# A change to a kernel

A Trainium2 kernel in raw Bass. Each change is traced through the code before it is run; then its result is given, and at the end why.

## The inputs

From the reference program:

~~~python
kernel_name = 'mk_xattn_seq_d2_seqx_r8_d480f5'
~~~

The reference program's inputs, by name, type and shape:

~~~text
x: float32 [8, 256, 128]
ctx_1024: float32 [8, 256, 128]
fside_1x16xSxS2_0: float32 [1, 16, 256, 256]
mask_BxSxS2_bk1: bool [8, 256, 256]
mask_BxSxS2_bk0: bool [8, 256, 256]
L0_xattn_attn_2d_bias: float32 [1, 16, 256, 256]
L0_xattn_sa_wq: float32 [128, 128]
L0_xattn_sa_bq: float32 [128]
L0_xattn_sa_wk: float32 [128, 128]
L0_xattn_sa_bk: float32 [128]
L0_xattn_sa_wv: float32 [128, 128]
L0_xattn_sa_bv: float32 [128]
L0_xattn_sa_wo: float32 [128, 128]
L0_xattn_sa_bo: float32 [128]
L0_xattn_sa_g: float32 [128]
L0_xattn_sa_b: float32 [128]
L0_xattn_ca_wq: float32 [128, 128]
L0_xattn_ca_bq: float32 [128]
L0_xattn_ca_wk: float32 [128, 128]
L0_xattn_ca_bk: float32 [128]
L0_xattn_ca_wv: float32 [128, 128]
L0_xattn_ca_bv: float32 [128]
L0_xattn_ca_wo: float32 [128, 128]
L0_xattn_ca_bo: float32 [128]
L0_xattn_ca_g: float32 [128]
L0_xattn_ca_b: float32 [128]
L0_xattn_ff_w1: float32 [128, 512]
L0_xattn_ff_b1: float32 [512]
L0_xattn_ff_w2: float32 [512, 128]
L0_xattn_ff_b2: float32 [128]
L0_xattn_ff_g: float32 [128]
L0_xattn_ff_b: float32 [128]
L1_xattn_qn_w: float32 [128]
L1_xattn_qn_b: float32 [128]
L1_xattn_cn_w: float32 [128]
L1_xattn_cn_b: float32 [128]
L1_xattn_n2_w: float32 [128]
L1_xattn_n2_b: float32 [128]
L1_xattn_q_w: float32 [128, 128]
L1_xattn_kv_w: float32 [128, 256]
L1_xattn_proj_w: float32 [128, 128]
L1_xattn_proj_b: float32 [128]
L1_xattn_fc1_w: float32 [128, 512]
L1_xattn_fc1_b: float32 [512]
L1_xattn_fc2_w: float32 [512, 128]
L1_xattn_fc2_b: float32 [128]
~~~

## The kernel

This version passes the check below. Parts that the changes do not touch are left out, as marked.

~~~python
import concourse.bass as bass
from concourse import mybir
from contextlib import ExitStack
B, S, D, H, F = 8, 256, 128, 16, 512
P = 128
HD = D // H
NT = S // P
HG = 4
NG = H // HG
PARTS = 4
EPS = 1e-5
MASKED = -2.0 ** 100
SCALE = {"A": float(D) ** -0.5, "C": float(D) ** -0.5, "L": float(HD) ** -0.5}
WEIGHTS = ["Aq", "Ak", "Av", "Cq", "Ck", "Cv", "Ao", "Co", "Lq", "Lk", "Lv", "Lo"]
W_FF = {"w1": 12 * D, "w2": 12 * D + F, "fc1": 12 * D + 2 * F, "fc2": 12 * D + 3 * F}
W_COLS = 12 * D + 4 * F
COLUMN = {"Aq": 0, "Ak": 1, "Cq": 2, "Ck": 3, "b1": 4, "fc1_b": 8}
N_COLUMN = 12
VECTORS = ["Av_b", "Cv_b", "Ao_b", "Co_b", "Lo_b", "ln_A_g", "ln_A_b", "ln_C_g", "ln_C_b", "ln_F_g", "ln_F_b",
           "ln_Q_g", "ln_Q_b", "ln_K_g", "ln_K_b", "ln_N_g", "ln_N_b", "ff_b2", "fc2_b"]
LEAD_S, LEAD_M, LEAD_E = 4, 3, 2
S_BANKS, T_BANKS = 3, 2
N_SCORES, N_PROBS = 4, 3
COPY_ON_DVE = (1, 3)
STEPS = {
    "first": {2: [("qk", "C", 1, 0)], 3: [("split", "C", 1, 0)], 4: [("v", "C", 1, 0)], 6: [("sel", "C", 1, 0)],
              7: [("sel", "C", 1, 1)], 8: [("sel", "C", 1, 2)], 9: [("sel", "C", 1, 3)], 12: [("fin", "A", 1, 0)]},
    "C": {0: [("qk", "A", 1, 0)], 1: [("split", "A", 1, 0)], 2: [("v", "A", 1, 0)], 4: [("fin", "A", 0, 1)],
          5: [("sel", "A", 1, 0)], 6: [("oT", "A", 0, 0)], 7: [("sel", "A", 1, 1)], 8: [("oproj", "A", 0, 0)],
          9: [("sel", "A", 1, 2)], 10: [("sel", "A", 1, 3)], 12: [("fin", "C", 0, 0), ("maskA", "A", 1, 0)]},
    "L": {0: [("qk", "C", 1, 0)], 1: [("split", "C", 1, 0)], 2: [("v", "C", 1, 0)], 4: [("fin", "C", 0, 1)],
          5: [("sel", "C", 1, 0)], 6: [("oT", "C", 0, 0), ("resA", "A", 1, 0)], 7: [("sel", "C", 1, 1)],
          8: [("oproj", "C", 0, 0)], 9: [("sel", "C", 1, 2)], 10: [("sel", "C", 1, 3)], 11: [("ffT", "F", 0, 0)],
          12: [("fin", "L", -1, 0)], 13: [("ff1", "F", 0, 0)], 14: [("ff1", "F", 0, 1)]},
    "A": {0: [("ff2", "F", 0, 0)], 1: [("lnK", "K", 0, 0)], 3: [("lnQ", "Q", 0, 0)], 4: [("fin", "L", -1, 1)],
          6: [("oT", "L", -1, 0)], 7: [("lT", "L", 0, 0)], 8: [("oproj", "L", -1, 0)], 9: [("qk", "L", 0, 0)],
          10: [("split", "L", 0, 0), ("v", "L", 0, 0), ("resL", "L", 0, 0)], 12: [("fin", "A", 1, 0), ("maskL", "L", 0, 0)],
          11: [("sel", "L", 0, 0)], 13: [("sel", "L", 0, 1)], 14: [("sel", "L", 0, 2)], 15: [("sel", "L", 0, 3)]},
}
def both(more):
    table = {h: list(use) for h, use in more.items()}
    for n, kind in enumerate("LA"):
        for h in range(H):
            for use in STEPS[kind].get(h, []):
                if use[0] not in ("fin", "oT", "oproj", "resL", "maskL") or use[1] == "C":
                    table.setdefault(min((n * H + h + 2) // 2, H - 1), []).append(use)
    return table
# ... lines 48 to 52 left out
TICK_AT = {1: 0, 2: 1, 3: 2, 5: 3, 7: 4, 9: 5, 11: 6, 13: 7, 14: 8, 15: 9}
CROWDED = ("start", "end")
NO_PSUM = ("maskA", "maskL", "resA", "resL", "lnK", "lnQ", "split")
PREPARE = [("qk", 0), ("split", 0), ("v", 0), ("sel", 0), ("sel", 1), ("sel", 2), ("sel", 3)]
def stages(kind, i, h):
    known = isinstance(i, int)
    return [(s, j, i + d, p) for s, j, d, p in STEPS[kind].get(h, []) if not known or 0 <= i + d < B]
def number_stage_banks():
    found, before = {}, [0, 0]
    def segment(uses):
        for n, use in enumerate(uses):
            found[use] = (n % 2, before[n % 2])
            before[n % 2] += 1
    def of(kind, i):
        return [u for h in range(H) for u in stages(kind, i, h) if u[0] not in NO_PSUM]
    segment([(s, "A", 0, p) for s, p in PREPARE if s not in NO_PSUM] + of("first", -1) + of("C", 0) + of("start", 0))
    for i in range(1, B - 1):
        segment(of("C", i) + of("L", i) + of("A", i))
    segment(of("C", B - 1) + of("end", B - 1) + of("last", B - 1) + of("drain", B - 1))
    return found
USES = number_stage_banks()
def two_layers(nc: bass.Bass, t_x, t_xT, t_c, t_cT, t_mask_a, t_mask_l, t_bias_a, t_bias_c, t_weights, t_columns,
               t_vectors, t_select, t_identity, t_out):
    f32, f32r, bf16, u8 = mybir.dt.float32, mybir.dt.float32r, mybir.dt.bfloat16, mybir.dt.uint8
    ALU, ACT = mybir.AluOpType, mybir.ActivationFunctionType
    with ExitStack() as ctx:
        def sb(name, shape, dt=f32):
            return ctx.enter_context(nc.sbuf_tensor(name, shape, dt))
        def bank(name):
            return ctx.enter_context(nc.psum_tensor(name, [P, 512], f32))
        def sem(name):
            return ctx.enter_context(nc.semaphore(name))
        bias = {"A": sb("bias_a", [P, H, NT, S]), "C": sb("bias_c", [P, H, NT, S])}
        q_stack = {j: sb(f"q_stack_{j}", [P, NG, S], f32r) for j in "ACL"}
        k_stack = {j: sb(f"k_stack_{j}", [P, NG, S], f32r) for j in "ACL"}
        values = {j: sb(f"values_{j}", [P, NT, H, HD + 1]) for j in "ACL"}
        neg_scores = sb("neg_scores", [P, N_SCORES, NT, S])
        neg_max_a = sb("neg_max_a", [P, NT, H])
        neg_max_cl = sb("neg_max_cl", [P, NT, H])
        probs = sb("probs", [P, N_PROBS, NT, S])
        probsT = sb("probsT", [P, 2, HG, NT, S])
# ... lines 94 to 96 left out
        attended = {j: sb(f"attended_{j}", [P, NT, D]) for j in "ACL"}
        attendedT = sb("attendedT", [P, S])
        qk_plain = sb("qk_plain", [P, 2, S])
        qk_high = sb("qk_high", [P, 2, S], f32r)
        qk_low = sb("qk_low", [P, 2, S], f32r)
        weights = sb("weights", [P, W_COLS])
        columns = sb("columns", [P, N_COLUMN])
        vectors = sb("vectors", [P, len(VECTORS), D])
        select = sb("select", [P, PARTS, NG, P], f32r)
        identity = sb("identity", [P, P])
        identity16 = sb("identity16", [P, P], bf16)
        xT, cT = sb("xT", [P, S]), sb("cT", [P, S])
# ... lines 109 to 112 left out
        residual = {j: sb(f"residual_{j}", [P, NT, D]) for j in "ACL"}
# ... lines 114 to 120 left out
        ffT = sb("ffT", [P, S])
# ... lines 122 to 124 left out
        def vec(name):
            return vectors[:, VECTORS.index(name), :]
        def vec2(name):
            return vectors[:, VECTORS.index(name):VECTORS.index(name) + 1, :].broadcast_to([P, NT, D])
        def weight(name):
            n = WEIGHTS.index(name)
            return weights[:, n * D:(n + 1) * D]
# ... lines 132 to 135 left out
        scores_ready = sem("scores_ready")
# ... lines 137 to 141 left out
        heads_ready = sem("heads_ready")
# ... lines 143 to 146 left out
        split_done = {j: sem(f"split_done_{j}") for j in "ACL"}
# ... lines 148 to 157 left out
        constants = sem("constants")
        late_weights = sem("late_weights")
        const_steps = sem("const_steps")
        pads_ready = sem("pads_ready")
        halves_ready = sem("halves_ready")
        bias_in = {j: [sem(f"bias_in_{j}{g}") for g in range(NG)] for j in "AC"}
        load = {n: sem(f"load_{n}") for n in ("xT", "cT", "x", "c", "mask_a", "mask_l")}
        stored = sem("stored")
        LN_STEPS = {k: 3 * NT + (2 if k == "F" else 1) for k in "ACFQK"} | {"N": 4 * NT + 1}
        LN_PARTS = {k: 4 if k == "A" else 3 for k in "ACFQK"} | {"N": 2}
        def wait(eng, semaphore, value):
            if not isinstance(value, int) or value > 0:
                eng.wait_ge(semaphore, value)
        def settle(eng, value):
            if not isinstance(value, int):
                eng.nop(nofuse=True)
        OFFSET = {(s, j, p): d for kind in "CLA" for u in STEPS[kind].values() for s, j, d, p in u}
        def normalised(eng, k, b, plus=0):
            wait(eng, ln_done[k], b * LN_PARTS[k] + (3 + plus))
# ... lines 177 to 183 left out
        def stage_taken(eng, stage, job, b, part):
            at, before = use_of(stage, job, b, part)
            wait(eng, stage_read[at], before + 1)
        def stage_full(eng, stage, job, b, part):
            at, before = use_of(stage, job, b, part)
            wait(eng, stage_filled[at], before + 1)
            return stage_bank[at], stage_read[at]
        def stage_free(eng, stage, job, b, part):
            at, before = use_of(stage, job, b, part)
            wait(eng, stage_read[at], before)
            return stage_bank[at], stage_filled[at]
        PER = 3 * H
        def times(t, per=1, plus=0):
            i, c = t
            return i * (PER * per) + (c * per + plus)
        def copies(t, on_dve):
            i, c = t
            mine = [h for h in range(HG) if (h in COPY_ON_DVE) == on_dve]
            return i * (PER // HG * len(mine)) + (c // HG * len(mine) + sum(h <= c % HG for h in mine))
        def group(t):
            i, c = t
            return i * (PER // HG) + c // HG
        def fins_before(t):
            i, c = t
            return i * (PER // (H // 2)) + c // (H // 2)
        def later(t, n):
            return t[0], t[1] + n
        def run_jobs(eng, warm, step, tick):
            def slot(kind, i, job, b, t0, prev, nxt):
                for h in range(H):
                    step(h, kind, i, job, b, t0, prev, nxt)
            warm("A", 0, (0, 0))
            slot("first", -1, "A", 0, (0, 0), None, ("C", 0, (0, 16)))
            slot("C", 0, "C", 0, (0, H), ("A", 0, (0, 0)), ("A", 1, (0, 2 * H)))
            slot("start", 0, "A", 1, (0, 2 * H), ("C", 0, (0, H)), ("C", 1, (1, 0)))
            with eng.Fori(1, B - 1) as i:
                slot("C", i, "C", i, (i, 0), ("A", i, (i, -H)), ("L", i - 1, (i, H)))
                slot("L", i, "L", i - 1, (i, H), ("C", i, (i, 0)), ("A", i + 1, (i, 2 * H)))
                slot("A", i, "A", i + 1, (i, 2 * H), ("L", i - 1, (i, H)), ("C", i + 1, (i, 3 * H)))
            z = B - 1
            slot("C", z, "C", z, (z, 0), ("A", z, (z, -H)), ("L", z - 1, (z, H)))
            slot("end", z, "L", z - 1, (z, H), ("C", z, (z, 0)), None)
            warm("L", z, (z, 2 * H))
            slot("last", z, "L", z, (z, 2 * H), ("L", z - 1, (z, H)), None)
            for h in range(H):
                step(h, "drain", z, None, 0, None, ("L", z, (z, 2 * H)), None)
                if h in TICK_AT:
                    tick(TICK_AT[h])
# ... lines 232 to 239 left out
        def own(job, b):
            return "A" if job == "L" and isinstance(b, int) and b == B - 1 else job
# ... lines 242 to 245 left out
        block = ctx.enter_context(nc.Block())
        @block.sync
        def _(sp):
            for_w = weights[:, 0:6 * D]
            sp.dma_start(xT[:], t_xT[0]).then_inc(load["xT"], 16)
            sp.dma_start(for_w, t_weights[:, 0:6 * D]).then_inc(constants, 16)
            sp.dma_start(columns[:], t_columns).then_inc(constants, 16)
            sp.dma_start(probsT[:, 0, :, :, :].rearrange("p a b c -> p (a b c)"), t_select).then_inc(constants, 16)
            sp.dma_start(identity[:], t_identity).then_inc(constants, 16)
            sp.dma_start(vectors[:], t_vectors.rearrange("(a n) d -> a n d", a=1)
                         .broadcast_to([P, len(VECTORS), D])).then_inc(constants, 16)
            sp.dma_start(mask_a8[:], t_mask_a[0].rearrange("(t p) k -> p t k", p=P)).then_inc(load["mask_a"], 16)
            sp.dma_start(cT[:], t_cT[0]).then_inc(load["cT"], 16)
            for j, source in (("A", t_bias_a), ("C", t_bias_c)):
                for g in range(NG):
                    for h in range(g * HG, g * HG + HG):
                        sp.dma_start(bias[j][:, h, :, :], source[h].rearrange("(t p) k -> p t k", p=P))\
                            .then_inc(bias_in[j][g], 16)
                if j == "A":
                    sp.dma_start(x_tok[:], t_x[0].rearrange("(t p) d -> p t d", p=P)).then_inc(load["x"], 16)
                    sp.dma_start(weights[:, 6 * D:], t_weights[:, 6 * D:]).then_inc(late_weights, 16)
            def load_batch(i, more):
                if more:
                    wait(sp, split_done["C"], i * 2 + 2)
                    settle(sp, i)
                    sp.dma_start(xT[:], t_xT[i + 1]).then_inc(load["xT"], 16)
                    wait(sp, mask_ready["A"], i + 1)
                    settle(sp, i)
                    sp.dma_start(mask_a8[:], t_mask_a[i + 1].rearrange("(t p) k -> p t k", p=P))\
                        .then_inc(load["mask_a"], 16)
                    wait(sp, res_ready["A"], i + 1)
                    settle(sp, i)
                    sp.dma_start(x_tok[:], t_x[i + 1].rearrange("(t p) d -> p t d", p=P)).then_inc(load["x"], 16)
                    wait(sp, heads_ready, group((i, 0) if not isinstance(i, int) or i > 0 else (0, H)) + 1)
                    settle(sp, i)
                    sp.dma_start(cT[:], t_cT[i + 1]).then_inc(load["cT"], 16)
                wait(sp, ln_steps["K"], i * LN_STEPS["K"])
                settle(sp, i)
                sp.dma_start(c_tok[:], t_c[i].rearrange("(t p) d -> p t d", p=P)).then_inc(load["c"], 16)
                wait(sp, mask_ready["L"], i * 1)
                settle(sp, i)
                sp.dma_start(mask_l8[:], t_mask_l[i].rearrange("(t p) k -> p t k", p=P)).then_inc(load["mask_l"], 16)
            load_batch(0, True)
            with sp.Fori(1, B - 1) as i:
                load_batch(i, True)
            load_batch(B - 1, False)
            with sp.Fori(0, B) as b:
                sp.wait_ge(results_ready, b + 1)
                settle(sp, b)
                sp.dma_start(t_out[b].rearrange("(t p) d -> p t d", p=P), x2[:, b, :, :]).then_inc(stored, 16)
            sp.wait_ge(stored, B * 16)
        @block.tensor
        def _(pe):
            def scores(job, b, h, t):
                g, j = h // HG, h % HG
                out = score_bank[t[1] % S_BANKS]
                if h == 0 and isinstance(b, int):
                    stage_taken(pe, "v", job, b, 0)
                    for n in range(4):
                        stage_taken(pe, "sel", job, b, n)
                if h == 0 and job == "A":
                    wait(pe, mask_ready["A"], b + 1)
                wait(pe, maxima_ready, times(t, NT, -NT * (S_BANKS - 1)))
                if job == "A":
                    pe.matmul(out[:], identity16[:], mask_a[:].rearrange("p t k -> p (t k)"), start=True, stop=False,
                              skip_group_check=True)
                for qt in range(NT):
                    last = pe.matmul(out[:, qt * S:(qt + 1) * S],
                                     q_stack[own(job, b)][32 * j:32 * j + 32, g, qt * P:(qt + 1) * P],
                                     k_stack[own(job, b)][32 * j:32 * j + 32, g, :], start=job != "A", stop=True,
                                     skip_group_check=True)
                last.then_inc(scores_ready, 1)
            def turn(h, t):
                out = turn_bank[h % T_BANKS]
                before = later(t, -T_BANKS)
                wait(pe, copied_dve if before[1] % HG in COPY_ON_DVE else copied_act,
                     copies(before, before[1] % HG in COPY_ON_DVE))
                wait(pe, exps_ready, times(t, NT, NT))
                for qt in range(NT):
                    for kt in range(NT):
                        last = pe.transpose(out[:, kt * S + qt * P:kt * S + (qt + 1) * P],
                                            probs[:, t[1] % N_PROBS, qt, kt * P:(kt + 1) * P], identity[:])
                last.then_inc(turned, 1)
# ... lines 329 to 339 left out
            def dense(use, t_fin):
# ... lines 341 to 353 left out
                elif stage == "qk":
                    source = "xT" if job == "A" else "cT"
                    wait(pe, load[source], b * 16 + 16)
                elif stage == "sel":
                    wait(pe, split_done[job], b * 2 + 2)
                elif stage == "v" and job == "L":
                    stage_taken(pe, "lT", job, b, 0)
                elif stage == "lT":
# ... lines 362 to 386 left out
                    k_in = {"A": xT[:], "C": cT[:], "L": lT[:, 1, :]}[job]
                    pe.matmul(out[:, 0:S], weight(job + "q"), q_in, start=True, stop=True)
                    last = pe.matmul(out[:, S:2 * S], weight(job + "k"), k_in, start=True, stop=True)
                elif stage == "sel":
                    side = part // 2
                    for n in range(2):
                        g = part % 2 * 2 + n
                        pe.matmul(out[:, n * S:(n + 1) * S], select[:, 2 * side, g, :], qk_high[:, side, :],
                                  start=True, stop=False)
                        last = pe.matmul(out[:, n * S:(n + 1) * S], select[:, 2 * side + 1, g, :],
                                         qk_low[:, side, :], start=False, stop=True)
                elif stage == "v":
                    source = {"A": xT[:], "C": cT[:], "L": lT[:, 1, :]}[job]
                    for kt in range(NT):
# ... lines 401 to 427 left out
            def warm(job, b, t0):
                for h in range(LEAD_S):
                    scores(job, b, h, later(t0, h))
# ... lines 431 to 443 left out
            def feed_forward(b, part):
                if part == 0:
                    pe.wait_ge(ln_steps["N"], (b + 1) * LN_STEPS["N"])
                    wait(pe, rows_copied, b)
                    for qt in range(NT):
                        last = pe.transpose(score_bank[0][:, qt * P:(qt + 1) * P], normed["A"][:, qt, :], identity[:])
                    last.then_inc(rows_turned, 1)
                elif part == 1:
                    pe.wait_ge(rows_copied, b + 1)
                    for n in range(2):
                        wait(pe, gelus_ready, b * 2 + (n - 1))
                        hidden(turn_bank[n], "fc1", n).then_inc(hidden_ready, 1)
                else:
                    pe.wait_ge(gelus_ready, b * 2 + 2)
                    wait(pe, results_ready, b)
                    from_hidden(score_bank[1], "fc2", b % 2).then_inc(out_ready, 1)
            def tick(k):
                for part in range(3):
                    if 0 <= k - part < B:
                        feed_forward(k - part, part)
            pe.wait_ge(constants, 5 * 16)
            pe.wait_ge(const_steps, 5)
            pe.wait_ge(pads_ready, 3)
            for stage, part in PREPARE:
                dense((stage, "A", 0, part), None)
            run_jobs(pe, warm, step, tick)
        @block.vector
        def _(dve):
# ... lines 472 to 492 left out
            def layer_norm(k, b, source, first=0):
                done, n = ln_steps[k], b * LN_STEPS[k] + first
                for qt in range(NT):
                    dve.bn_stats(out=stats[k][:, qt, :], in_=source(qt)).then_inc(done, 1)
                for qt in range(NT):
                    dve.wait_ge(done, n + 1 + qt)
                    settle(dve, b)
                    dve.bn_aggr(out=mean_var[k][:, qt, :], in_=stats[k][:, qt, :]).then_inc(done, 1)
                dve.wait_ge(done, n + 2 * NT)
                dve.tensor_scalar(mean_var[k][:, :, 1], mean_var[k][:, :, 1], EPS, None, ALU.add).then_inc(done, 1)
                to = normed["A"] if k == "N" else normed[k]
                for qt in range(NT):
                    dve.scalar_tensor_tensor(out=to[:, qt, :], in0=source(qt), scalar=mean_var[k][:, qt, 0:1],
                                             in1=vec(f"ln_{k}_g"), op0=ALU.subtract, op1=ALU.mult).then_inc(done, 1)
            def dense(use, t_fin):
# ... lines 508 to 525 left out
                elif stage == "oproj":
# ... lines 527 to 530 left out
                        dve.tensor_tensor(x2[:, b, :, :], rows, residual["L"][:], op=ALU.add).then_inc(read, 1)
                    else:
                        if job == "A":
                            wait(dve, res_ready["A"], b + 1)
                        else:
                            normalised(dve, "A", b, 1)
                        dve.tensor_tensor(summed[:], rows, residual[job][:], op=ALU.add).then_inc(read, 1)
                        stage_taken(dve, *use)
                        layer_norm(job, b, lambda qt: summed[:, qt, :])
                elif stage == "split":
                    stage_taken(dve, "qk", job, b, 0)
                    dve.tensor_copy(qk_high[:], qk_plain[:]).then_inc(split_done[job], 1)
                    dve.wait_ge(split_done[job], b * 2 + 1)
                    dve.tensor_tensor(qk_low[:], qk_plain[:], qk_high[:].bitcast(f32), op=ALU.subtract)\
                        .then_inc(split_done[job], 1)
                elif stage == "sel" and part % 2 == 1:
                    source, read = stage_full(dve, *use)
                    to = (q_stack if part // 2 == 0 else k_stack)[own(job, b)]
                    dve.tensor_copy(to[:, 2:4, :].rearrange("p g s -> p (g s)"), source[:]).then_inc(read, 1)
                elif stage == "v" and job != "L":
                    source, read = stage_full(dve, *use)
                    dve.tensor_tensor(values[own(job, b)][:, :, :, 0:HD],
                                      source[:, 0:NT * D].rearrange("p (t h c) -> p t h c", t=NT, h=H),
                                      vec2(job + "v_b").rearrange("p t (h c) -> p t h c", h=H), op=ALU.add)\
                        .then_inc(read, 1)
                elif stage == "ff2":
                    source, read = stage_full(dve, *use)
# ... lines 558 to 561 left out
                    dve.scalar_tensor_tensor(out=summed[:], in0=ff_out[:], scalar=0.0, in1=normed["C"][:],
                                             op0=ALU.max, op1=ALU.add).then_inc(ln_steps["F"], 1)
# ... lines 564 to 572 left out
            def warm(job, b, t0):
                for h in range(LEAD_M):
                    maximum(job, b, h, later(t0, h))
# ... lines 576 to 585 left out
            def norm_rows(b):
                stage_taken(dve, "oproj", "L", b, 0)
                wait(dve, rows_turned, b)
                layer_norm("N", b, lambda qt: x2[:, b, qt, :])
                dve.wait_ge(ln_done["N"], b * LN_PARTS["N"] + 1)
                for qt in range(NT):
                    dve.wait_ge(ln_steps["N"], b * LN_STEPS["N"] + (2 * NT + 2 + qt))
                    dve.scalar_tensor_tensor(out=normed["A"][:, qt, :], in0=normed["A"][:, qt, :],
                                             scalar=rstd["N"][:, qt:qt + 1], in1=vec("ln_N_b"), op0=ALU.mult,
                                             op1=ALU.add).then_inc(ln_steps["N"], 1)
            def add_result(b):
                dve.wait_ge(ln_done["N"], b * LN_PARTS["N"] + 2)
                dve.wait_ge(out_ready, b + 1)
                dve.tensor_tensor(x2[:, b, :, :], score_bank[1][:, 0:NT * D].rearrange("p (t d) -> p t d", t=NT),
                                  x2[:, b, :, :], op=ALU.add).then_inc(results_ready, 1)
# ... lines 601 to 604 left out
                    norm_rows(k + 1)
                if 0 <= k - 2 < B:
                    add_result(k - 2)
            dve.wait_ge(constants, 5 * 16)
            dve.tensor_copy(select[:].rearrange("p a g c -> p (a g c)"),
                            probsT[:, 0, :, :, :].rearrange("p a b c -> p (a b c)")).then_inc(const_steps, 1)
            dve.tensor_copy(identity16[:], identity[:]).then_inc(const_steps, 1)
            dve.memset(head_bank[:], 0.0).then_inc(const_steps, 1)
            for job in "AC":
                at = COLUMN[job + "q"]
                dve.tensor_scalar(columns[:, at:at + 1], columns[:, at:at + 1], SCALE[job], None, ALU.mult)\
                    .then_inc(const_steps, 1)
            for stage, part in PREPARE:
                dense((stage, "A", 0, part), None)
            run_jobs(dve, warm, step, tick)
        @block.scalar
        def _(act):
            def exponentials(h, t, job):
                least = neg_max_a if job == "A" else neg_max_cl
                wait(act, turned, times(t, 1, 1 - N_PROBS))
                for qt in range(NT):
                    wait(act, maxima_ready, times(t, NT, qt + 1))
# ... lines 627 to 638 left out
            def dense(use):
                stage, job, b, part = use
                if stage == "qk":
                    source, read = stage_full(act, *use)
                    if job == "L":
                        act.activation(qk_plain[:, 0, :], source[:, 0:S], ACT.Copy, scale=SCALE[job])
                        act.activation(qk_plain[:, 1, :], source[:, S:2 * S], ACT.Copy).then_inc(read, 1)
                    else:
                        at = COLUMN[job + "q"]
                        act.activation(qk_plain[:, 0, :], source[:, 0:S], ACT.Identity, bias=columns[:, at:at + 1],
                                       scale=SCALE[job])
                        act.activation(qk_plain[:, 1, :], source[:, S:2 * S], ACT.Identity,
                                       bias=columns[:, at + 1:at + 2]).then_inc(read, 1)
                elif stage == "sel" and part % 2 == 0:
                    source, read = stage_full(act, *use)
                    to = (q_stack if part // 2 == 0 else k_stack)[own(job, b)]
                    act.activation(to[:, 0:2, :].rearrange("p g s -> p (g s)"), source[:], ACT.Copy).then_inc(read, 1)
                elif stage == "v" and job == "L":
                    source, read = stage_full(act, *use)
                    act.activation(values[own(job, b)][:, :, :, 0:HD],
                                   source[:, 0:NT * D].rearrange("p (t h c) -> p t h c", t=NT, h=H), ACT.Copy)\
                        .then_inc(read, 1)
                elif stage in ("oT", "ffT"):
                    source, read = stage_full(act, *use)
                    act.activation((attendedT if stage == "oT" else ffT)[:], source[:, 0:S], ACT.Copy).then_inc(read, 1)
                elif stage == "lT":
                    source, read = stage_full(act, *use)
                    act.activation(lT[:].rearrange("p a s -> p (a s)"), source[:], ACT.Copy).then_inc(read, 1)
                elif stage == "ff1":
                    source, read = stage_full(act, *use)
                    hidden(source, part, ACT.Relu, "b1", 0).then_inc(read, 1)
# ... lines 670 to 676 left out
            def warm(job, b, t0):
                for h in range(LEAD_E):
                    exponentials(h, later(t0, h), job)
# ... lines 680 to 695 left out
            def copy_rows(b):
                act.wait_ge(rows_turned, b + 1)
                wait(act, hidden_ready, b * 2)
                act.activation(ffT[:], score_bank[0][:, 0:S], ACT.Copy).then_inc(rows_copied, 1)
            def gelus(b):
                wait(act, out_ready, b - 1)
                for n in range(2):
                    act.wait_ge(hidden_ready, b * 2 + (n + 1))
                    hidden(turn_bank[n], n, ACT.Gelu, "fc1_b", b % 2).then_inc(gelus_ready, 1)
            def tick(k):
                if k < B:
                    copy_rows(k)
                if 0 <= k - 1 < B:
                    gelus(k - 1)
            act.wait_ge(constants, 5 * 16)
            act.wait_ge(const_steps, 5)
            for stage, part in PREPARE:
                dense((stage, "A", 0, part))
            run_jobs(act, warm, step, tick)
        @block.gpsimd
        def _(pool):
# ... lines 717 to 726 left out
            def dense(use, t_before):
                stage, job, b, part = use
                if stage == "maskA":
                    wait(pool, load["mask_a"], b * 16 + 16)
                    if t_before:
                        wait(pool, scores_ready, times(t_before))
                    settle(pool, b)
                    pool.tensor_scalar(mask_a[:], mask_a8[:], MASKED, None, ALU.mult).then_inc(mask_ready["A"], 1)
                elif stage == "maskL":
                    wait(pool, load["mask_l"], b * 16 + 16)
                    if t_before:
                        wait(pool, maxima_ready, times(t_before, NT))
                    settle(pool, b)
                    pool.tensor_scalar(masks[own("L", b)][:], mask_l8[:], MASKED, None, ALU.mult).then_inc(mask_ready["L"], 1)
                elif stage == "resA":
                    wait(pool, load["x"], b * 16 + 16)
                    wait(pool, ln_steps["A"], b * LN_STEPS["A"] - 3 * NT)
                    pool.tensor_tensor(residual["A"][:], x_tok[:], vec2("Ao_b"), op=ALU.add).then_inc(res_ready["A"], 1)
                elif stage == "oproj" and job in "AC":
                    normalise(job, b)
                    if job == "A":
                        normalised(pool, "A", b)
                        pool.tensor_tensor(residual["C"][:], normed["A"][:], vec2("Co_b"), op=ALU.add)\
                            .then_inc(ln_done["A"], 1)
                elif stage == "ff2":
                    normalise("F", b)
                elif stage in ("lnQ", "lnK"):
                    normalise(job, b)
                elif stage == "resL":
                    if not isinstance(b, int) or b > 0:
                        stage_taken(pool, "oproj", "L", b - 1, 0)
                    normalised(pool, "F", b)
                    pool.tensor_tensor(residual["L"][:], normed["F"][:], vec2("Lo_b"), op=ALU.add)\
                        .then_inc(res_ready["L"], 1)
            def step(h, kind, i, job, b, t0, prev, nxt):
                for use in stages(kind, i, h):
                    dense(use, later(prev[2], H) if prev else None)
            pool.memset(minus_half[:], -0.5).then_inc(halves_ready, 1)
            pool.wait_ge(halves_ready, 1)
            def rows(b):
                pool.wait_ge(ln_steps["N"], b * LN_STEPS["N"] + (2 * NT + 1))
                pool.tensor_tensor(rstd["N"][:], mean_var["N"][:, :, 1], minus_half[:], op=ALU.pow)\
                    .then_inc(ln_done["N"], 1)
                pool.wait_ge(ln_steps["N"], b * LN_STEPS["N"] + (3 * NT + 1))
                pool.tensor_tensor(x2[:, b, :, :], x2[:, b, :, :], vec2("fc2_b"), op=ALU.add).then_inc(ln_done["N"], 1)
# ... lines 772 to 776 left out
            for job in "ACL":
                pool.memset(values[job][:, :, :, HD:HD + 1], 1.0).then_inc(pads_ready, 1)
            dense(("maskA", "A", 0, 0), None)
            pool.wait_ge(constants, 5 * 16)
            dense(("resA", "A", 0, 0), None)
            run_jobs(pool, lambda *_: None, step, tick)
def selections():
    import numpy as np
    m = np.zeros((P, PARTS, NG, P), np.float32)
    for g in range(NG):
        for j in range(HG):
            for part in range(PARTS):
                for d in range(HD):
                    row, col = (g * HG + j) * HD + d, 32 * j + HD * part + d
                    m[row, part // 2, g, col] = 1.0
                    m[row, 2 + part % 2, g, col] = 1.0
    return m.reshape(P, PARTS * NG * P)
def kernel(**inputs):
    import numpy as np
    import concourse.bacc as bacc
    from concourse.bass_utils import run_bass_kernel_spmd
    a = {k: np.asarray(v) for k, v in inputs.items()}
    l0, l1 = "L0_xattn_", "L1_xattn_"
    kv = a[l1 + "kv_w"]
    square = [a[l0 + "sa_wq"], a[l0 + "sa_wk"], a[l0 + "sa_wv"], a[l0 + "ca_wq"], a[l0 + "ca_wk"], a[l0 + "ca_wv"],
              a[l0 + "sa_wo"], a[l0 + "ca_wo"], a[l1 + "q_w"], kv[:, :D], kv[:, D:], a[l1 + "proj_w"]]
    def by_rows(w):
        return w.reshape(F // P, P, D).transpose(1, 0, 2).reshape(P, F)
    weights = np.concatenate(square + [a[l0 + "ff_w1"], by_rows(a[l0 + "ff_w2"]), a[l1 + "fc1_w"],
                                       by_rows(a[l1 + "fc2_w"])], axis=1)
    columns = np.concatenate([a[l0 + n].reshape(-1, P) for n in ("sa_bq", "sa_bk", "ca_bq", "ca_bk", "ff_b1")]
                             + [a[l1 + "fc1_b"].reshape(-1, P)], axis=0).T
    names = {"Av_b": l0 + "sa_bv", "Cv_b": l0 + "ca_bv", "Ao_b": l0 + "sa_bo", "Co_b": l0 + "ca_bo",
             "Lo_b": l1 + "proj_b", "ln_A_g": l0 + "sa_g", "ln_A_b": l0 + "sa_b", "ln_C_g": l0 + "ca_g",
             "ln_C_b": l0 + "ca_b", "ln_F_g": l0 + "ff_g", "ln_F_b": l0 + "ff_b", "ln_Q_g": l1 + "qn_w",
             "ln_Q_b": l1 + "qn_b", "ln_K_g": l1 + "cn_w", "ln_K_b": l1 + "cn_b", "ln_N_g": l1 + "n2_w",
             "ln_N_b": l1 + "n2_b", "ff_b2": l0 + "ff_b2", "fc2_b": l1 + "fc2_b"}
    arrays = {
        "x": a["x"], "x_turned": a["x"].transpose(0, 2, 1),
        "ctx": a["ctx_1024"], "ctx_turned": a["ctx_1024"].transpose(0, 2, 1),
        "mask_self": a["mask_BxSxS2_bk1"], "mask_cross": a["mask_BxSxS2_bk0"],
        "bias_self": a["fside_1x16xSxS2_0"][0], "bias_cross": a[l0 + "attn_2d_bias"][0],
        "weights": weights, "columns": columns, "vectors": np.stack([a[names[n]] for n in VECTORS]),
        "selections": selections(), "identity": np.eye(P, dtype=np.float32),
    }
    nc = bacc.Bacc("TRN2", target_bir_lowering=False, num_devices=1)
    args = []
    for name in arrays:
        arrays[name] = np.ascontiguousarray(arrays[name])
        args.append(nc.dram_tensor("in_" + name, arrays[name].shape, mybir.dt.from_np(arrays[name].dtype),
                                   kind="ExternalInput").ap())
    args.append(nc.dram_tensor("out", (B, S, D), mybir.dt.float32, kind="ExternalOutput").ap())
    two_layers(nc, *args)
    r = run_bass_kernel_spmd(nc, [{"in_" + n: v for n, v in arrays.items()}], core_ids=[0])
    return r.results[0]["out"]
~~~

## The check

Each version is built for the chip and then run in the instruction-level simulator with its race detector on. The run must end, and the outputs must be finite and agree with the reference within bounds. A version can fail by a data race, a semaphore race, a deadlock, NaN or inf, wrong values, a read of memory that it has not written, or a refusal by the build. The simulator fills memory that was never written with NaN and refuses most reads of bytes that still belong to an earlier tile. The race detector takes semaphore waits and drains, with what follows from them, as order. Queue order serves between TensorE's matmuls and transposes, except in the row-tile case below; on another engine it does not order a compute instruction's write after an earlier compute instruction's read, whatever the distance. It also counts as data races, when nothing orders them, two engines on one PSUM bank and 32-partition quadrant, reads included; two matmuls from different row tiles of one tiling mode into one bank and quadrant; and two Pool instructions in which different Q7 cores both read or both write the same 16 partitions, the cores being counted from each operand's start partition. A wait on an engine's compute instruction covers its earlier compute instructions. Most reads of SBUF or PSUM bytes last written under another tensor's name are refused, padding included.

## Change 1, to the kernel above

~~~diff
--- before.py
+++ after.py
@@ -23,19 +23,17 @@
 N_SCORES, N_PROBS = 4, 3
 COPY_ON_DVE = (1, 3)
 STEPS = {
-    "first": {2: [("qk", "C", 1, 0)], 3: [("split", "C", 1, 0)], 4: [("v", "C", 1, 0)], 6: [("sel", "C", 1, 0)],
-              7: [("sel", "C", 1, 1)], 8: [("sel", "C", 1, 2)], 9: [("sel", "C", 1, 3)], 12: [("fin", "A", 1, 0)]},
+    "first": {2: [("qk", "C", 1, 0)], 3: [("split", "C", 1, 0)], 4: [("v", "C", 1, 0)], 12: [("fin", "A", 1, 0)]},
     "C": {0: [("qk", "A", 1, 0)], 1: [("split", "A", 1, 0)], 2: [("v", "A", 1, 0)], 4: [("fin", "A", 0, 1)],
-          5: [("sel", "A", 1, 0)], 6: [("oT", "A", 0, 0)], 7: [("sel", "A", 1, 1)], 8: [("oproj", "A", 0, 0)],
-          9: [("sel", "A", 1, 2)], 10: [("sel", "A", 1, 3)], 12: [("fin", "C", 0, 0), ("maskA", "A", 1, 0)]},
+          6: [("oT", "A", 0, 0)], 8: [("oproj", "A", 0, 0)],
+          12: [("fin", "C", 0, 0), ("maskA", "A", 1, 0)]},
     "L": {0: [("qk", "C", 1, 0)], 1: [("split", "C", 1, 0)], 2: [("v", "C", 1, 0)], 4: [("fin", "C", 0, 1)],
-          5: [("sel", "C", 1, 0)], 6: [("oT", "C", 0, 0), ("resA", "A", 1, 0)], 7: [("sel", "C", 1, 1)],
-          8: [("oproj", "C", 0, 0)], 9: [("sel", "C", 1, 2)], 10: [("sel", "C", 1, 3)], 11: [("ffT", "F", 0, 0)],
+          6: [("oT", "C", 0, 0), ("resA", "A", 1, 0)], 8: [("oproj", "C", 0, 0)], 11: [("ffT", "F", 0, 0)],
           12: [("fin", "L", -1, 0)], 13: [("ff1", "F", 0, 0)], 14: [("ff1", "F", 0, 1)]},
     "A": {0: [("ff2", "F", 0, 0)], 1: [("lnK", "K", 0, 0)], 3: [("lnQ", "Q", 0, 0)], 4: [("fin", "L", -1, 1)],
           6: [("oT", "L", -1, 0)], 7: [("lT", "L", 0, 0)], 8: [("oproj", "L", -1, 0)], 9: [("qk", "L", 0, 0)],
           10: [("split", "L", 0, 0), ("v", "L", 0, 0), ("resL", "L", 0, 0)], 12: [("fin", "A", 1, 0), ("maskL", "L", 0, 0)],
-          11: [("sel", "L", 0, 0)], 13: [("sel", "L", 0, 1)], 14: [("sel", "L", 0, 2)], 15: [("sel", "L", 0, 3)]},
+          }
 }
 def both(more):
     table = {h: list(use) for h, use in more.items()}
@@ -53,7 +51,7 @@
 TICK_AT = {1: 0, 2: 1, 3: 2, 5: 3, 7: 4, 9: 5, 11: 6, 13: 7, 14: 8, 15: 9}
 CROWDED = ("start", "end")
 NO_PSUM = ("maskA", "maskL", "resA", "resL", "lnK", "lnQ", "split")
-PREPARE = [("qk", 0), ("split", 0), ("v", 0), ("sel", 0), ("sel", 1), ("sel", 2), ("sel", 3)]
+PREPARE = ["qk", "split", "v"]
 def stages(kind, i, h):
     known = isinstance(i, int)
     return [(s, j, i + d, p) for s, j, d, p in STEPS[kind].get(h, []) if not known or 0 <= i + d < B]
@@ -65,14 +63,14 @@
             before[n % 2] += 1
     def of(kind, i):
         return [u for h in range(H) for u in stages(kind, i, h) if u[0] not in NO_PSUM]
-    segment([(s, "A", 0, p) for s, p in PREPARE if s not in NO_PSUM] + of("first", -1) + of("C", 0) + of("start", 0))
+    segment([(s, "A", 0, 0) for s in PREPARE if s not in NO_PSUM] + of("first", -1) + of("C", 0) + of("start", 0))
     for i in range(1, B - 1):
         segment(of("C", i) + of("L", i) + of("A", i))
     segment(of("C", B - 1) + of("end", B - 1) + of("last", B - 1) + of("drain", B - 1))
     return found
 USES = number_stage_banks()
 def two_layers(nc: bass.Bass, t_x, t_xT, t_c, t_cT, t_mask_a, t_mask_l, t_bias_a, t_bias_c, t_weights, t_columns,
-               t_vectors, t_select, t_identity, t_out):
+               t_vectors, t_identity, t_out):
     f32, f32r, bf16, u8 = mybir.dt.float32, mybir.dt.float32r, mybir.dt.bfloat16, mybir.dt.uint8
     ALU, ACT = mybir.AluOpType, mybir.ActivationFunctionType
     with ExitStack() as ctx:
@@ -102,7 +100,6 @@
         weights = sb("weights", [P, W_COLS])
         columns = sb("columns", [P, N_COLUMN])
         vectors = sb("vectors", [P, len(VECTORS), D])
-        select = sb("select", [P, PARTS, NG, P], f32r)
         identity = sb("identity", [P, P])
         identity16 = sb("identity16", [P, P], bf16)
         xT, cT = sb("xT", [P, S]), sb("cT", [P, S])
@@ -160,9 +157,11 @@
         const_steps = sem("const_steps")
         pads_ready = sem("pads_ready")
         halves_ready = sem("halves_ready")
+        stacks_in = {j: sem(f"stacks_in_{j}") for j in "ACL"}
         bias_in = {j: [sem(f"bias_in_{j}{g}") for g in range(NG)] for j in "AC"}
         load = {n: sem(f"load_{n}") for n in ("xT", "cT", "x", "c", "mask_a", "mask_l")}
         stored = sem("stored")
+        STACK_DMAS = 16 * 2 * PARTS
         LN_STEPS = {k: 3 * NT + (2 if k == "F" else 1) for k in "ACFQK"} | {"N": 4 * NT + 1}
         LN_PARTS = {k: 4 if k == "A" else 3 for k in "ACFQK"} | {"N": 2}
         def wait(eng, semaphore, value):
@@ -246,11 +245,16 @@
         block = ctx.enter_context(nc.Block())
         @block.sync
         def _(sp):
+            def rows(tensor, first, start, per_head, per_group):
+                whole = tensor[:]
+                row = whole.ap[0][0]
+                group_step = per_group * row if per_group else S
+                return bass.AP(whole.tensor, first * row + start, [[row, HD], [per_head * row, HG],
+                                                                   [group_step, NG], [1, S]])
             for_w = weights[:, 0:6 * D]
             sp.dma_start(xT[:], t_xT[0]).then_inc(load["xT"], 16)
             sp.dma_start(for_w, t_weights[:, 0:6 * D]).then_inc(constants, 16)
             sp.dma_start(columns[:], t_columns).then_inc(constants, 16)
-            sp.dma_start(probsT[:, 0, :, :, :].rearrange("p a b c -> p (a b c)"), t_select).then_inc(constants, 16)
             sp.dma_start(identity[:], t_identity).then_inc(constants, 16)
             sp.dma_start(vectors[:], t_vectors.rearrange("(a n) d -> a n d", a=1)
                          .broadcast_to([P, len(VECTORS), D])).then_inc(constants, 16)
@@ -264,11 +268,20 @@
                 if j == "A":
                     sp.dma_start(x_tok[:], t_x[0].rearrange("(t p) d -> p t d", p=P)).then_inc(load["x"], 16)
                     sp.dma_start(weights[:, 6 * D:], t_weights[:, 6 * D:]).then_inc(late_weights, 16)
-            def load_batch(i, more):
-                if more:
-                    wait(sp, split_done["C"], i * 2 + 2)
-                    settle(sp, i)
-                    sp.dma_start(xT[:], t_xT[i + 1]).then_inc(load["xT"], 16)
+            def stack(job, b, t_free):
+                wait(sp, split_done[job], b * 2 + 2)
+                wait(sp, scores_ready, times(t_free))
+                settle(sp, b)
+                for side, to in ((0, q_stack[own(job, b)]), (1, k_stack[own(job, b)])):
+                    for part in range(PARTS):
+                        high = part < 2 if side == 0 else part % 2 == 0
+                        sp.dma_start(rows(to, HD * part, 0, HD * PARTS, None),
+                                     rows(qk_high if high else qk_low, 0, side * S, HD, HD * HG))\
+                            .then_inc(stacks_in[job], 16)
+            def load_batch(i, last=False):
+                first = isinstance(i, int) and i == 0
+                c0 = (0, H) if first else (i, 0)
+                if not last:
                     wait(sp, mask_ready["A"], i + 1)
                     settle(sp, i)
                     sp.dma_start(mask_a8[:], t_mask_a[i + 1].rearrange("(t p) k -> p t k", p=P))\
@@ -276,19 +289,33 @@
                     wait(sp, res_ready["A"], i + 1)
                     settle(sp, i)
                     sp.dma_start(x_tok[:], t_x[i + 1].rearrange("(t p) d -> p t d", p=P)).then_inc(load["x"], 16)
-                    wait(sp, heads_ready, group((i, 0) if not isinstance(i, int) or i > 0 else (0, H)) + 1)
-                    settle(sp, i)
-                    sp.dma_start(cT[:], t_cT[i + 1]).then_inc(load["cT"], 16)
                 wait(sp, ln_steps["K"], i * LN_STEPS["K"])
                 settle(sp, i)
                 sp.dma_start(c_tok[:], t_c[i].rearrange("(t p) d -> p t d", p=P)).then_inc(load["c"], 16)
                 wait(sp, mask_ready["L"], i * 1)
                 settle(sp, i)
                 sp.dma_start(mask_l8[:], t_mask_l[i].rearrange("(t p) k -> p t k", p=P)).then_inc(load["mask_l"], 16)
-            load_batch(0, True)
-            with sp.Fori(1, B - 1) as i:
-                load_batch(i, True)
-            load_batch(B - 1, False)
+                if not last:
+                    stack("A", i + 1, c0)
+                    wait(sp, heads_ready, group(c0) + 1)
+                    settle(sp, i)
+                    sp.dma_start(cT[:], t_cT[i + 1]).then_inc(load["cT"], 16)
+                    stack("C", i + 1, later(c0, H))
+                    if not isinstance(i, int) or i + 2 < B:
+                        load_xT(i + 2)
+                stack("L", i, later(c0, 2 * H) if not last else c0)
+            def load_xT(b):
+                wait(sp, split_done["C"], b * 2)
+                settle(sp, b)
+                sp.dma_start(xT[:], t_xT[b]).then_inc(load["xT"], 16)
+            stack("A", 0, (0, 0))
+            stack("C", 0, (0, 0))
+            load_xT(1)
+            load_batch(0)
+            with sp.Fori(1, B - 2) as i:
+                load_batch(i)
+            load_batch(B - 2)
+            load_batch(B - 1, last=True)
             with sp.Fori(0, B) as b:
                 sp.wait_ge(results_ready, b + 1)
                 settle(sp, b)
@@ -301,8 +328,8 @@
                 out = score_bank[t[1] % S_BANKS]
                 if h == 0 and isinstance(b, int):
                     stage_taken(pe, "v", job, b, 0)
-                    for n in range(4):
-                        stage_taken(pe, "sel", job, b, n)
+                if h == 0:
+                    wait(pe, stacks_in[job], b * STACK_DMAS + STACK_DMAS)
                 if h == 0 and job == "A":
                     wait(pe, mask_ready["A"], b + 1)
                 wait(pe, maxima_ready, times(t, NT, -NT * (S_BANKS - 1)))
@@ -354,8 +381,6 @@
                 elif stage == "qk":
                     source = "xT" if job == "A" else "cT"
                     wait(pe, load[source], b * 16 + 16)
-                elif stage == "sel":
-                    wait(pe, split_done[job], b * 2 + 2)
                 elif stage == "v" and job == "L":
                     stage_taken(pe, "lT", job, b, 0)
                 elif stage == "lT":
@@ -387,14 +412,6 @@
                     k_in = {"A": xT[:], "C": cT[:], "L": lT[:, 1, :]}[job]
                     pe.matmul(out[:, 0:S], weight(job + "q"), q_in, start=True, stop=True)
                     last = pe.matmul(out[:, S:2 * S], weight(job + "k"), k_in, start=True, stop=True)
-                elif stage == "sel":
-                    side = part // 2
-                    for n in range(2):
-                        g = part % 2 * 2 + n
-                        pe.matmul(out[:, n * S:(n + 1) * S], select[:, 2 * side, g, :], qk_high[:, side, :],
-                                  start=True, stop=False)
-                        last = pe.matmul(out[:, n * S:(n + 1) * S], select[:, 2 * side + 1, g, :],
-                                         qk_low[:, side, :], start=False, stop=True)
                 elif stage == "v":
                     source = {"A": xT[:], "C": cT[:], "L": lT[:, 1, :]}[job]
                     for kt in range(NT):
@@ -461,11 +478,11 @@
                 for part in range(3):
                     if 0 <= k - part < B:
                         feed_forward(k - part, part)
-            pe.wait_ge(constants, 5 * 16)
-            pe.wait_ge(const_steps, 5)
+            pe.wait_ge(constants, 4 * 16)
+            pe.wait_ge(const_steps, 4)
             pe.wait_ge(pads_ready, 3)
-            for stage, part in PREPARE:
-                dense((stage, "A", 0, part), None)
+            for stage in PREPARE:
+                dense((stage, "A", 0, 0), None)
             run_jobs(pe, warm, step, tick)
         @block.vector
         def _(dve):
@@ -539,14 +556,18 @@
                         layer_norm(job, b, lambda qt: summed[:, qt, :])
                 elif stage == "split":
                     stage_taken(dve, "qk", job, b, 0)
+                    if job == "C":
+                        wait(dve, stacks_in["A"], b * STACK_DMAS + STACK_DMAS)
+                    elif job == "L":
+                        wait(dve, stacks_in["C"], b * STACK_DMAS + 2 * STACK_DMAS if not isinstance(b, int)
+                             else min(b + 2, B) * STACK_DMAS)
+                    else:
+                        wait(dve, stacks_in["C"], b * STACK_DMAS)
+                        wait(dve, stacks_in["L"], b * STACK_DMAS - STACK_DMAS)
                     dve.tensor_copy(qk_high[:], qk_plain[:]).then_inc(split_done[job], 1)
                     dve.wait_ge(split_done[job], b * 2 + 1)
                     dve.tensor_tensor(qk_low[:], qk_plain[:], qk_high[:].bitcast(f32), op=ALU.subtract)\
                         .then_inc(split_done[job], 1)
-                elif stage == "sel" and part % 2 == 1:
-                    source, read = stage_full(dve, *use)
-                    to = (q_stack if part // 2 == 0 else k_stack)[own(job, b)]
-                    dve.tensor_copy(to[:, 2:4, :].rearrange("p g s -> p (g s)"), source[:]).then_inc(read, 1)
                 elif stage == "v" and job != "L":
                     source, read = stage_full(dve, *use)
                     dve.tensor_tensor(values[own(job, b)][:, :, :, 0:HD],
@@ -605,17 +626,15 @@
                     norm_rows(k + 1)
                 if 0 <= k - 2 < B:
                     add_result(k - 2)
-            dve.wait_ge(constants, 5 * 16)
-            dve.tensor_copy(select[:].rearrange("p a g c -> p (a g c)"),
-                            probsT[:, 0, :, :, :].rearrange("p a b c -> p (a b c)")).then_inc(const_steps, 1)
+            dve.wait_ge(constants, 4 * 16)
             dve.tensor_copy(identity16[:], identity[:]).then_inc(const_steps, 1)
             dve.memset(head_bank[:], 0.0).then_inc(const_steps, 1)
             for job in "AC":
                 at = COLUMN[job + "q"]
                 dve.tensor_scalar(columns[:, at:at + 1], columns[:, at:at + 1], SCALE[job], None, ALU.mult)\
                     .then_inc(const_steps, 1)
-            for stage, part in PREPARE:
-                dense((stage, "A", 0, part), None)
+            for stage in PREPARE:
+                dense((stage, "A", 0, 0), None)
             run_jobs(dve, warm, step, tick)
         @block.scalar
         def _(act):
@@ -649,10 +668,6 @@
                                        scale=SCALE[job])
                         act.activation(qk_plain[:, 1, :], source[:, S:2 * S], ACT.Identity,
                                        bias=columns[:, at + 1:at + 2]).then_inc(read, 1)
-                elif stage == "sel" and part % 2 == 0:
-                    source, read = stage_full(act, *use)
-                    to = (q_stack if part // 2 == 0 else k_stack)[own(job, b)]
-                    act.activation(to[:, 0:2, :].rearrange("p g s -> p (g s)"), source[:], ACT.Copy).then_inc(read, 1)
                 elif stage == "v" and job == "L":
                     source, read = stage_full(act, *use)
                     act.activation(values[own(job, b)][:, :, :, 0:HD],
@@ -707,10 +722,10 @@
                     copy_rows(k)
                 if 0 <= k - 1 < B:
                     gelus(k - 1)
-            act.wait_ge(constants, 5 * 16)
-            act.wait_ge(const_steps, 5)
-            for stage, part in PREPARE:
-                dense((stage, "A", 0, part))
+            act.wait_ge(constants, 4 * 16)
+            act.wait_ge(const_steps, 4)
+            for stage in PREPARE:
+                dense((stage, "A", 0, 0))
             run_jobs(act, warm, step, tick)
         @block.gpsimd
         def _(pool):
@@ -777,20 +792,9 @@
             for job in "ACL":
                 pool.memset(values[job][:, :, :, HD:HD + 1], 1.0).then_inc(pads_ready, 1)
             dense(("maskA", "A", 0, 0), None)
-            pool.wait_ge(constants, 5 * 16)
+            pool.wait_ge(constants, 4 * 16)
             dense(("resA", "A", 0, 0), None)
             run_jobs(pool, lambda *_: None, step, tick)
-def selections():
-    import numpy as np
-    m = np.zeros((P, PARTS, NG, P), np.float32)
-    for g in range(NG):
-        for j in range(HG):
-            for part in range(PARTS):
-                for d in range(HD):
-                    row, col = (g * HG + j) * HD + d, 32 * j + HD * part + d
-                    m[row, part // 2, g, col] = 1.0
-                    m[row, 2 + part % 2, g, col] = 1.0
-    return m.reshape(P, PARTS * NG * P)
 def kernel(**inputs):
     import numpy as np
     import concourse.bacc as bacc
@@ -817,7 +821,7 @@
         "mask_self": a["mask_BxSxS2_bk1"], "mask_cross": a["mask_BxSxS2_bk0"],
         "bias_self": a["fside_1x16xSxS2_0"][0], "bias_cross": a[l0 + "attn_2d_bias"][0],
         "weights": weights, "columns": columns, "vectors": np.stack([a[names[n]] for n in VECTORS]),
-        "selections": selections(), "identity": np.eye(P, dtype=np.float32),
+        "identity": np.eye(P, dtype=np.float32),
     }
     nc = bacc.Bacc("TRN2", target_bir_lowering=False, num_devices=1)
     args = []
~~~

### Trace

1. The hunks, in order.
- `STEPS` loses every `"sel"` entry. `PREPARE` becomes `["qk", "split", "v"]`, and `number_stage_banks` follows it.
- `t_select`, the SBUF tensor `select`, `selections()` and its array go.
- Semaphores `stacks_in[j]` and the constant `STACK_DMAS = 16 * 2 * PARTS` arrive.
- SP: `rows` builds 4-dim access patterns, and the select load goes. `stack` issues eight DMAs from `qk_high`/`qk_low` into `q_stack`/`k_stack`. `load_batch` is reordered, `load_xT` is split off, and the loop becomes `Fori(1, B - 2)`.
- PE: `scores` waits on `stacks_in`. The sel matmuls and their waits go, and the constant waits become 4*16 and 4.
- DVE: `split` waits on `stacks_in`. The sel copies and the select copy go.
- ACT: the sel copies go. ACT and Pool constant waits change.

2. Constants. SP now increments `constants` for `for_w`, `columns`, `identity` and `vectors`, which is 4 * 16 = 64. Every waiter asks `4 * 16`. `const_steps` is raised by `identity16`, the `head_bank` memset and two column scalings, which is 4, and PE and ACT wait for 4. The argument list and the `arrays` order both run vectors, identity, out. These agree.

3. Stage banks. `segment` numbers uses from the same tables the engines walk through `stages`. With sel gone from `STEPS` and `PREPARE`, USES has no sel key, and no printed call to `stage_taken(..., "sel", ...)` remains. `use_of` is left out, so its loop arithmetic cannot be read. The printed numbering is self-consistent.

4. Layout of the stacks. The old `selections()` put feature d of head j, part p at column `32 * j + HD * part + d`. On the q side parts 0,1 were high and 2,3 low; on the k side even parts were high. The new code has `first = HD * part`, `per_head = HD * PARTS = 32`, and `high = part < 2 if side == 0 else part % 2 == 0`. The source starts at `side * S`, with head step 8 rows and group step 32 rows. Row (g*4+j)*8+d goes to partition 32j+8p+d, group g. As a flat mapping this equals the old one.

5. Semaphore values. One `stack` adds 2 * 4 * 16 = 128 = `STACK_DMAS`. `scores` at h 0 waits `b * 128 + 128`: 128 for b = 0, 512 for b = 3, 1024 for b = 7. These are full totals for that job up to b, and its next `stack` is issued only after this wait, so partial completions of several DMAs cannot satisfy them early.

6. Does `split` protect `qk_high` before overwriting it? Split C b waits A's (b+1)*128. Split A b waits C's b*128 and L's (b-1)*128. Split L b waits C's (b+2)*128, capped by `min(b + 2, B)`. For b = 3 that is 640, reached after C stacks 0 to 4; for b = 7 it is 1024, reached after eight. SP order is A0, C0, then in batch i: A(i+1), C(i+1), L(i), which is the order of the splits in the steady loop. No early overwrite and no cycle shows. The "start" table is in the omitted lines 48 to 52.

7. Is the destination free when `stack` writes it? `stack("A", i + 1, c0)` waits `scores_ready` for times(c0): 16 at i = 0, 48i later. That is the count after the A slot's sixteen scores. `stack("C", i + 1, later(c0, H))` waits for the C slot's. For L at i = B - 1, `own` redirects to A's stack and the wait is times((7, 0)) = 336, after A's last scores. These close on their counts.

8. `xT` reload. `load_xT(i + 2)` waits `split_done["C"]` at 2(i+2), that is splits C0 to C(i+1). Within the tables, v A (i+1) precedes split C (i+1) on PE's side, because qk C comes after v A on the tensor queue and the split waits on that qk. The last constant call is batch 5's, `load_xT(7)`, the final trip of `Fori(1, 6)`; batch 6 skips because 8 is not below 8. Eight loads of `xT` in all match eight qk waits.

9. Legality of the new operands, first by dtype. `q_stack` and `k_stack` are `sb(..., f32r)`, and so are `qk_high` and `qk_low`. `rows` builds `bass.AP(whole.tensor, ...)` with no bitcast, so both sides keep f32r. The DMA is `sp.dma_start(rows(to, ...), rows(qk_high if high else qk_low, ...))`, on the SP queue. Does equal dtype mean no cast? The Trainium skill's DMA page ("DMA: Bandwidth & Descriptors") answers otherwise. A float32r source is read as float32, so a float32r destination always counts as a cast; casts belong to GpSimd's DMAs alone, and that split is enforced at build time. All eight DMAs of every `stack` have an f32r destination on SP. The first is `stack("A", 0, (0, 0))`, emitted unconditionally.

10. Does any older line contradict this? The removed path loaded the select data into `probsT`, a plain f32 tensor, and then used a DVE `tensor_copy` into f32r `select`. Every other printed SP destination is f32 or a mask buffer. Hence no earlier printed DMA shows an f32r destination accepted.

11. Legality by access pattern. The destination is [[row, 8], [32 * row, 4], [S, 4], [1, 256]] with row = NG * S = 1024 elements. Dim 1 steps 32768 elements, a whole 32 partitions, on the SBUF side. The source has row = 512 and steps 8 and 32 rows in dims 1 and 2. The same DMA page says partitions come from dim 0 only, and later steps move inside the partition's row. The third head would be 3 * 131072 = 393216 bytes further along, past the 224 KiB of a partition. So the mapping of step 4 holds only under a flat reading. This is a second, independent fault, of mis-addressing or out-of-bounds kind, met when the DMA runs or when its pattern is checked.

12. Weighing. Counts, ordering and layout logic close. These faults stand in `stack`: the f32r destination on an SP DMA, refused while the kernel is built and independent of any schedule, and the partition step in non-leading dims. The first is met earliest. The forecast is a refusal at build; the lesser alternatives are an out-of-bounds or foreign-bytes access.

Verdict before the run: the build refuses it (chance of passing: 6 in 100).

### Result

The version was refused by the build.

~~~text
ValueError: only gpsimd can initiate dmas that cast (dtypes that differ, or float32r to float32r), but attempted to cast in_=AP(tensor=SBTensorHandle(name='qk_high', shape=VecI64([128, 2, 256]), dtype=dt.float32r, base_partition=0, manual_sbuf_range=None, manual_base_name=None, donated_from=None), offset=0, ap=[[512, 8], [4096, 4], [16384, 4], [1, 256]], const_val=None, runtime_checks=(), dep_tracking_offset=None) to out=AP(tensor=SBTensorHandle(name='q_stack_A', shape=VecI64([128, 4, 256]), dtype=dt.float32r, base_partition=0, manual_sbuf_range=None, manual_base_name=None, donated_from=None), offset=0, ap=[[1024, 8], [32768, 4], [256, 4], [1, 256]], const_val=None, runtime_checks=(), dep_tracking_offset=None)
  line 833, in kernel: two_layers(nc, *args)
  line 246, in two_layers: @block.sync
  line 311, in _: stack("A", 0, (0, 0))
  line 278, in stack: sp.dma_start(rows(to, HD * part, 0, HD * PARTS, None),
~~~

## Trying a fix

Step 9 found it: `qk_high` to `q_stack_A`, both `dt.float32r`, is a cast that `sp` may not issue; all eight DMAs share it. GpSimd must issue them, keeping rounded producers. Step 11's partition steps, 4096, 16384 and 32768, need separate eight-row pieces.

~~~diff
--- before.py
+++ after.py
@@ -162,5 +162,5 @@
         load = {n: sem(f"load_{n}") for n in ("xT", "cT", "x", "c", "mask_a", "mask_l")}
         stored = sem("stored")
-        STACK_DMAS = 16 * 2 * PARTS
+        STACK_DMAS = 16 * 2 * PARTS * H
         LN_STEPS = {k: 3 * NT + (2 if k == "F" else 1) for k in "ACFQK"} | {"N": 4 * NT + 1}
         LN_PARTS = {k: 4 if k == "A" else 3 for k in "ACFQK"} | {"N": 2}
@@ -246,10 +246,4 @@
         @block.sync
         def _(sp):
-            def rows(tensor, first, start, per_head, per_group):
-                whole = tensor[:]
-                row = whole.ap[0][0]
-                group_step = per_group * row if per_group else S
-                return bass.AP(whole.tensor, first * row + start, [[row, HD], [per_head * row, HG],
-                                                                   [group_step, NG], [1, S]])
             for_w = weights[:, 0:6 * D]
             sp.dma_start(xT[:], t_xT[0]).then_inc(load["xT"], 16)
@@ -269,14 +263,4 @@
                     sp.dma_start(x_tok[:], t_x[0].rearrange("(t p) d -> p t d", p=P)).then_inc(load["x"], 16)
                     sp.dma_start(weights[:, 6 * D:], t_weights[:, 6 * D:]).then_inc(late_weights, 16)
-            def stack(job, b, t_free):
-                wait(sp, split_done[job], b * 2 + 2)
-                wait(sp, scores_ready, times(t_free))
-                settle(sp, b)
-                for side, to in ((0, q_stack[own(job, b)]), (1, k_stack[own(job, b)])):
-                    for part in range(PARTS):
-                        high = part < 2 if side == 0 else part % 2 == 0
-                        sp.dma_start(rows(to, HD * part, 0, HD * PARTS, None),
-                                     rows(qk_high if high else qk_low, 0, side * S, HD, HD * HG))\
-                            .then_inc(stacks_in[job], 16)
             def load_batch(i, last=False):
                 first = isinstance(i, int) and i == 0
@@ -297,18 +281,13 @@
                 sp.dma_start(mask_l8[:], t_mask_l[i].rearrange("(t p) k -> p t k", p=P)).then_inc(load["mask_l"], 16)
                 if not last:
-                    stack("A", i + 1, c0)
                     wait(sp, heads_ready, group(c0) + 1)
                     settle(sp, i)
                     sp.dma_start(cT[:], t_cT[i + 1]).then_inc(load["cT"], 16)
-                    stack("C", i + 1, later(c0, H))
                     if not isinstance(i, int) or i + 2 < B:
                         load_xT(i + 2)
-                stack("L", i, later(c0, 2 * H) if not last else c0)
             def load_xT(b):
                 wait(sp, split_done["C"], b * 2)
                 settle(sp, b)
                 sp.dma_start(xT[:], t_xT[b]).then_inc(load["xT"], 16)
-            stack("A", 0, (0, 0))
-            stack("C", 0, (0, 0))
             load_xT(1)
             load_batch(0)
@@ -748,4 +727,19 @@
                     settle(pool, b)
                     pool.tensor_scalar(mask_a[:], mask_a8[:], MASKED, None, ALU.mult).then_inc(mask_ready["A"], 1)
+                elif stage == "split":
+                    wait(pool, split_done[job], b * 2 + 2)
+                    if t_before:
+                        wait(pool, scores_ready, times(t_before))
+                    settle(pool, b)
+                    for side, to in ((0, q_stack[own(job, b)]), (1, k_stack[own(job, b)])):
+                        for part in range(PARTS):
+                            high = part < 2 if side == 0 else part % 2 == 0
+                            source = qk_high if high else qk_low
+                            for head in range(H):
+                                g, j = head // HG, head % HG
+                                first = HD * PARTS * j + HD * part
+                                pool.dma_start(to[first:first + HD, g, :],
+                                               source[head * HD:(head + 1) * HD, side, :])\
+                                    .then_inc(stacks_in[job], 16)
                 elif stage == "maskL":
                     wait(pool, load["mask_l"], b * 16 + 16)
@@ -793,4 +787,5 @@
                 pool.memset(values[job][:, :, :, HD:HD + 1], 1.0).then_inc(pads_ready, 1)
             dense(("maskA", "A", 0, 0), None)
+            dense(("split", "A", 0, 0), None)
             pool.wait_ge(constants, 4 * 16)
             dense(("resA", "A", 0, 0), None)
~~~

GpSimd may issue float32r casts, and each piece now names eight consecutive partitions on both sides. One stack makes 128 DMAs, so `STACK_DMAS` is 2048 and the last total 16384. Pool meets each `split` at its table step, with the same score counts as before. The new risks are Pool blocking in a slot whose table is left out, a descriptor limit, and an ordering fault that the refusal hid. A pass is somewhat likelier than not. Chance of passing: 62 in 100.

The patched version passed the check.

The pass confirms the cure: GpSimd issues the casts in eight-row pieces. It was not run on a chip. Neither half was tested alone. SP gives up the row moves, and Pool now waits for each split. "GpSimd must issue them" is too strong: float32 views would not cast on SP. "the same score counts as before" is false: L 0 waited for 48 and L 7 for 336. Pool waits for the end of the previous slot's scores, which gives 32 in "start" and 352 in "end"; that these two splits stand there rests on left-out tables. The split of A 0 is a direct call before `run_jobs`, not a table step.

## Why change 1 failed

The deciding rule stands in the message and on the Trainium skill's DMA page: moving float32r into float32r is a cast, and a cast belongs to GpSimd's queue. Before the change no printed DMA touched these tensors. ACT and DVE wrote the stacks from PSUM, DVE wrote the high and low halves, and the selection data came in through the plain float32 `probsT`.

On a chip. The build refuses this version, so no program exists and nothing reaches a chip.

The trace in hindsight. The forecast was right, and step 9 decided it. Step 11 says "The third head would be 3 * 131072 = 393216 bytes further along"; that is the fourth head, and the third is at 2 * 131072 = 262144, already past 229376. Step 8 says "The last constant call is batch 5's"; batch 5 runs inside `Fori(1, B - 2)`, and the last `load_xT` with a constant argument is `load_xT(2)` from `load_batch(0)`. Step 10's "Every other printed SP destination is f32" rests on left-out declarations of `x_tok` and `c_tok`. Step 6 names its unseen lines; step 3 names `use_of`, but its "USES has no sel key" also rests on the tables in the left-out lines 48 to 52. The second fault of step 11 was not run alone; the patched version does not have it. The patched version issues the stacks from Pool with a larger `STACK_DMAS`, so its pass does not settle what steps 5 to 7 claim of SP's order and counts.

To carry over. When a change moves float32r tensors by a DMA from SP or ACT, check whether both sides are viewed as float32, since dtypes that differ are a cast and a float32r destination counts as a cast even from a float32r source; in a hand-built SBUF pattern, check that partitions step in dim 0 only.
